# A change to a kernel

A Trainium2 kernel in raw Bass. Each change is traced through the code before it is run; then its result is given, and at the end why.

## The inputs

From the reference program:

~~~python
kernel_name = 'mk_seq_preln_d2_jaxref_r4_53f6dd'
~~~

The reference program's inputs, by name, type and shape:

~~~text
L0_attn_x: float32 [4, 1024, 256]
L0_attn_ln_w: float32 [256]
L0_attn_ln_b: float32 [256]
L0_attn_Wi: float32 [64, 256]
L0_attn_bi: float32 [64]
L0_attn_Wf: float32 [64, 256]
L0_attn_bf: float32 [64]
L0_attn_Wz: float32 [64, 256]
L0_attn_bz: float32 [64]
L0_attn_Wo: float32 [64, 256]
L0_attn_bo: float32 [64]
L0_attn_Wp: float32 [256, 64]
L0_attn_bp: float32 [256]
L0_ffn_w12: float32 [8, 1024, 256]
L0_ffn_w3: float32 [8, 256, 512]
L0_ffn_gate_w: float32 [8, 256]
L1_attn_Q: float32 [64, 256, 16]
L1_attn_K: float32 [64, 256, 16]
L1_attn_V: float32 [64, 256, 16]
L1_attn_W: float32 [256, 64, 16]
L1_ffn_gate_w: bfloat16 [32, 256]
L1_ffn_bias: float32 [32]
L1_ffn_W1: bfloat16 [32, 256, 128]
L1_ffn_W3: bfloat16 [32, 256, 128]
L1_ffn_W2: bfloat16 [32, 128, 256]
L1_ffn_sw1: bfloat16 [128, 256]
L1_ffn_sw3: bfloat16 [128, 256]
L1_ffn_sw2: bfloat16 [256, 128]
~~~

## The kernel

This version passes the check below. Parts that the changes do not touch are left out, as marked.

~~~python
from contextlib import ExitStack
import concourse.bass as bass
from concourse import mybir
F32 = mybir.dt.float32
F32R = mybir.dt.float32r
BF16 = mybir.dt.bfloat16
I32 = mybir.dt.int32
U32 = mybir.dt.uint32
ALU = mybir.AluOpType
ACT = mybir.ActivationFunctionType
AX_X = mybir.AxisListType.X
P = 128
EPS = 1e-5
# ... lines 14 to 25 left out
    def done(self, ins):
        ins.then_inc(self.sem, 1)
        self.n += 1
    def sync(self):
        at = self.base + self.n
        self.eng.wait_ge(self.sem, at if self.i is None else self.i * self.per + at)
def network(nc, x_in, a_params, w12T, w3T, gate0T, wqkT, wvT, woT, swT, bias1, ewT, out):
    B, S, D = x_in.shape
    T = B * S
    NT = T // P
    KD = D // P
# ... lines 37 to 39 left out
    NH, DQ = wqkT.shape[2], wqkT.shape[3] // 2
    N = (a_params.shape[1] - 3 * D - 4 - 2 * KD) // (4 * KD)
# ... lines 42 to 44 left out
    G = 4
    GT = G * P
    NG = T // GT
# ... lines 48 to 53 left out
    QT = S // P
    NC2 = S // 512
    ATT_SCALE = (DQ / D) / DQ
    Z_SCALE = (DQ / D) ** 0.5 * (D / DQ) ** 0.5 / NH
    x_tiles = x_in.rearrange("b (i p) d -> p (b i) d", p=P)
# ... lines 59 to 65 left out
    xT_d = nc.dram_tensor("xT3", (NG, P, KD, GT), F32).ap()
# ... lines 67 to 69 left out
    with ExitStack() as ctx:
# ... lines 71 to 91 left out
        shifts = sb("shifts", [P, NT])
# ... lines 93 to 106 left out
        X = place("X", [P, NT, D])
# ... lines 108 to 112 left out
        PS = ctx.enter_context(nc.psum_tensor("PS", [P, 8, 512], F32))
# ... lines 114 to 119 left out
        a_xT = place("a_xT", [P, KD, 2 * S])
        a_rows = [place(f"a_rows{n}", [P, G, D]) for n in range(2)]
# ... lines 122 to 125 left out
        a_par = place("a_par", [P, a_params.shape[1]])
        a_wT = a_par[:, 0:KD * 4 * N].rearrange("p (k g n) -> p k g n", k=KD, g=4)
        a_wpT = [a_par[:, KD * 4 * N + b * D:KD * 4 * N + (b + 1) * D] for b in range(2)]
        a_bp = a_par[:, KD * 4 * N + 2 * D:KD * 4 * N + 3 * D]
        a_bias = a_par[:, KD * 4 * N + 3 * D:KD * 4 * N + 3 * D + 4]
        a_lnw = a_par[:, KD * 4 * N + 3 * D + 4:KD * 4 * N + 3 * D + 4 + KD]
        a_lnb = a_par[:, KD * 4 * N + 3 * D + 4 + KD:KD * 4 * N + 3 * D + 4 + 2 * KD]
        a_xstat = place("a_xstat", [P, 2 * QT, 6])
        a_xmv = place("a_xmv", [P, 2 * QT, 2])
        a_var = place("a_var", [P, 2 * QT])
        a_rstd = [place(f"a_rstd{n}", [P, 2 * QT]) for n in range(2)]
        a_shift = [place(f"a_shift{n}", [P, 2 * QT]) for n in range(2)]
        a_tmp = place("a_tmp", [P, 2 * QT])
# ... lines 139 to 166 left out
        b_xT = [place(f"b_xT{j}", [P, KD, GT]) for j in range(2)]
# ... lines 168 to 246 left out
        r_xT = place("r_xT", [P, KD, GT])
# ... lines 248 to 268 left out
        d_sth = [place(f"d_sth{j}", [I1, GT]) for j in range(2)]
        d_sh = [place(f"d_sh{j}", [I1, GT]) for j in range(2)]
# ... lines 271 to 285 left out
        d_xT = [place(f"d_xT{g}", [P, KD, GT]) for g in range(NG)]
# ... lines 287 to 292 left out
        s_x = [sem(f"x_loaded{g}") for g in range(NG)]
# ... lines 294 to 298 left out
        s_aw = sem("a_weights_loaded")
        s_we = sem("small_weights_ready")
        s_axn = sem("a_xn_ready")
        s_atp = sem("a_xn_transposed")
        s_axT = sem("a_xT_ready")
        s_agate = sem("a_gate_ready")
        s_agev = sem("a_gate_taken")
        s_stat = sem("statistics_ready")
        s_abp = sem("a_bias_added")
# ... lines 308 to 416 left out
        def tile_of(t, n):
            return X[:, bass.ds(t + n, 1), :].rearrange("p a d -> p (a d)")
        RSQRT_STEPS = 11
        def rsqrt(dve, st, var, rstd, tmp):
            st.done(dve.tensor_scalar(tmp[:, :].bitcast(I32), var[:, :].bitcast(I32), 1, None, ALU.logical_shift_right))
            st.sync()
            st.done(dve.tensor_scalar(rstd[:, :].bitcast(I32), tmp[:, :].bitcast(I32), -1.0, float(0x5F3759DF),
                                      ALU.mult, ALU.add))
            for _ in range(3):
                st.sync()
                st.done(dve.tensor_tensor(tmp[:, :], rstd[:, :], rstd[:, :], ALU.mult))
                st.sync()
                st.done(dve.scalar_tensor_tensor(tmp[:, :], tmp[:, :], -0.5, var[:, :], ALU.mult, ALU.mult))
                st.sync()
                st.done(dve.scalar_tensor_tensor(rstd[:, :], tmp[:, :], 1.5, rstd[:, :], ALU.add, ALU.mult))
            st.sync()
# ... lines 433 to 441 left out
        def all_rstds(dve, st, t=0, n=NT):
            v = variances[:, bass.ds(t, n)]
            st.done(dve.tensor_scalar(v, v, 1.0, EPS, ALU.mult, ALU.add))
            st.sync()
            rsqrt(dve, st, v, rstds[:, bass.ds(t, n)], rstds_tmp[:, bass.ds(t, n)])
        def apply_norm(dve, t, rows, xn_ready):
            for q in range(G):
                dve.tensor_scalar(rows[:, q, :], tile_of(t, q), means[:, bass.ds(t + q, 1)], rstds[:, bass.ds(t + q, 1)],
                                  ALU.subtract, ALU.mult).then_inc(xn_ready, 1)
        def transpose_group(pe, bank, rows):
            for k in range(KD):
                for q in range(G):
                    ins = pe.transpose(PS[:, bank + k, q * P:(q + 1) * P], rows[:, q, k * P:(k + 1) * P], ident[:, :])
            return ins
# ... lines 456 to 482 left out
        FIRST_ORDER = [[f"X{k}" for k in range(KD * S // GT)]
                       + [f"M{n}" for n in range(len(CHUNKS))] + ["T"] + [f"N{n}" for n in range(4)]]
        def places(orders):
# ... lines 486 to 496 left out
        def batch_turns(b, route, nxt):
            before = list(places(FIRST_ORDER)[1])
            if route:
                for r in range(2):
                    before[r] += places(batch_order(False, True))[1][r] - places(batch_order(True, True))[1][r]
            each = places(batch_order(route, True))[1]
            assert places(FIRST_ORDER)[2] == 0 and places(batch_order(route, True))[2] == 0
            return [{name: (r, b * each[r] + (before[r] + 1 + n)) for name, (r, n) in table.items()}
                    for table in places(batch_order(route, nxt))[0]]
        def splits(b, hd=0):
            return isinstance(b, int) and b == 0 and hd < NH
        def v_split(a):
            return 2 * a + 1
        def qk_split(head):
            return head + 3 if head else 2
        def first_turns():
            return {name: (r, n + 1) for name, (r, n) in places(FIRST_ORDER)[0][0].items()}
        FIRST_V_BANK = 6
        SHARED_BANK = (3, 0)
        EARLY = 3
        def shared_bank(g):
            return SHARED_BANK[g % 2] if g < EARLY else 6
# ... lines 519 to 531 stand in the diff
                sp.dma_start(acc0[g * GT:(g + 1) * GT, :].rearrange("(q p) d -> p q d", p=P), X[:, g * G:(g + 1) * G, :]).then_inc(s_xs, 16)
            for e in range(E0):
                for k in range(KD):
                    sp.dma_start(b_w12T[:, k, e * 2 * H0:(e + 1) * 2 * H0], w12T[:, k, e * 2 * H0:(e + 1) * 2 * H0]).then_inc(s_bw, 16)
            sp.wait_ge(s_const, 2)
            sp.sem_inc(s_pass, 1)
            with sp.Fori(0, E1) as r:
                sp.dma_start(routed1[bass.ds(r * C1, C1), :].rearrange("(a p) d -> p a d", p=P), b_empty[:, :, :]).then_inc(s_dz, 16)
            for g in range(GP):
                store_x1(g)
            sp.wait_ge(s_ah, 2)
            for k in range(KH):
                sp.dma_start(b_w3T[:, k, :], w3T[:, k, :]).then_inc(s_bw3, 16)
# ... lines 545 to 549 left out
            for g in range(GP, NG):
# ... lines 551 to 569 left out
            def load_x(g):
                sp.dma_start(X[:, g * G:(g + 1) * G, :], acc0[g * GT:(g + 1) * GT, :].rearrange("(q p) d -> p q d", p=P)).then_inc(s_x[g], 16)
# ... lines 572 to 655 left out
            for b in range(1, B):
                batch_operands(b, True, b < B - 1)
            for h in range(2):
                sp.wait_ge(s_cw[h], NPAIR * 16 + (B - 1) * NPAIR * 32)
# ... lines 660 to 682 left out
            for j, (rows, loaded) in enumerate(((d_acc, s_x), (d_acc1, s_sum))):
                sp.wait_ge(s_dyst[j], 32 * (E1 // 2))
                for g in range(NG):
                    sp.dma_start(rows[:, g * G:(g + 1) * G, :],
                                 acc[j][g * GT:(g + 1) * GT, :].rearrange("(q p) d -> p q d", p=P)).then_inc(loaded[g], 16)
            sp.wait_ge(s_out, 16 * NG)
        @block.gpsimd
        def _(pool):
# ... lines 691 to 703 left out
                                           base=0, pattern=[[-1, P]], channel_multiplier=1))
            st.done(pool.affine_select(out=tri[:, :], in_=tri[:, :], compare_op=ALU.is_gt, fill=0.0,
                                       base=0, pattern=[[1, P]], channel_multiplier=-1))
            st.sync()
            pool.sem_inc(s_const, 1)
            st.done(pool.memset(b_empty[:, :, :], 0.0))
            st.done(pool.memset(b_tail[:, :], 0.0))
            st.sync()
            st.done(pool.iota(b_tail[:, TOK:TOK + 1].bitcast(U32), pattern=[[0, 1]], base=T, channel_multiplier=1))
            for a in range(C1 // P):
                st.done(pool.iota(b_empty[:, a, TOK:TOK + 1].bitcast(U32), pattern=[[0, 1]], base=T + a * P, channel_multiplier=1))
            st.sync()
            pool.sem_inc(s_const, 1)
# ... lines 717 to 723 stand in the diff
                pool.tensor_tensor(b_w12l[:, k, cols], b_w12T[:, k, cols], b_w12h[k][:, cols].bitcast(F32), ALU.subtract).then_inc(s_wpl, 1)
            for g in range(NG):
                n = g % RBUF
                pool.wait_ge(s_bslot, g + 1)
                for q in range(G):
                    for k in range(K0):
                        pool.indirect_dma_start(
                            routed0, bass.IndirectOffsetOnAxis(ap=b_slot[n][:, q, k:k + 1], axis=0),
                            b_rows[n][:, q, :], None).then_inc(s_scat[n], 16)
                if g:
                    pool.wait_ge(s_scat[(g - 1) % RBUF], (g - 1) // RBUF * (16 * G * K0) + 16 * G * K0)
                    pool.sem_inc(s_bxnf, 1)
# ... lines 736 to 739 left out
            def add_rows(n, r):
                if not (isinstance(n, int) and n == 0):
# ... lines 742 to 812 left out
            for dst, cols in ((r_gwT[:, :, :].rearrange("p k e -> p (k e)"), slice(0, KD * E1)),
                              (r_s1T[:, :, :, :].rearrange("p k a i -> p (k a i)"), slice(KD * E1, KD * E1 + KD * 2 * I1)),
                              (r_s2T[:, :], slice(KD * E1 + KD * 2 * I1, KD * E1 + KD * 2 * I1 + D))):
                pool.tensor_copy(dst, r_swb[:, cols]).then_inc(s_dcast, 1)
# ... lines 817 to 819 left out
            for b in range(1, B):
                batch_adds(b, True, b < B - 1)
# ... lines 822 to 825 left out
            def add_rows(e, half, q):
                j = q % 2
                if not (isinstance(half, int) and half == 0):
# ... lines 829 to 834 left out
            pool.wait_ge(s_dax, 16 * (NT + 2 * (C1 // P) + ZERO_PARTS))
            for q in range(EBUF):
                add_rows(q, q // 2, q)
            with pool.Fori(0, E1 // EBUF - 1) as i:
                for q in range(EBUF):
                    add_rows(i * EBUF + (q + EBUF), i * (EBUF // 2) + (EBUF // 2 + q // 2), q)
        @block.scalar
        def _(act):
            st = Steps(act, s_act)
            act.wait_ge(s_aw, 16)
            for h in range(2):
                st.done(act.activation(a_wpT[h], a_wpT[h], ACT.Copy, scale=0.5))
# ... lines 847 to 877 stand in the diff
                m = (a_fs, a_is, a_c[p])[n]
                act.activation(m[:, :], m[:, :], (ACT.Exp, ACT.Exp, ACT.Tanh)[n]).then_inc(s_aexp, 1)
            def take_xT(g):
                act.wait_ge(s_btp, g + 1)
                act.activation(b_xT[g % 2][:, :, :].rearrange("p k t -> p (k t)"),
                               PS[:, 6:8, :].rearrange("p a n -> p (a n)"), ACT.Copy).then_inc(s_bxT, 1)
            def router_exp(g):
                act.wait_ge(s_bgap, g + 1)
                act.activation(b_ex[:, :], b_gap[:, :], ACT.Exp).then_inc(s_bex, 1)
            def high_weights(k, half):
                act.wait_ge(s_bw, 16 * E0 * KD)
                for e in range(half * E0 // 2, (half + 1) * E0 // 2):
                    cols = slice(e * 2 * H0, (e + 1) * 2 * H0)
# ... lines 891 to 901 stand in the diff
            take_gates(0, 7)
            make_rows(1, 0)
            make_rows(1, 1)
            scan_exps(0, 2)
            take_gate_xT(1, 0)
            make_rows(1, 2)
            take_gate_xT(1, 1)
            make_rows(1, 3)
            take_gate_xT(1, 2)
            take_gate_xT(1, 3)
            take_gates(1, 0, 1, 2, 3)
            take_xT(0)
# ... lines 914 to 916 left out
            take_gates(1, 4, 5)
            router_exp(0)
            take_gates(1, 6, 7)
            scan_exps(1, 2)
            take_xT(1)
            for g in range(1, NG):
# ... lines 923 to 925 left out
                if g in (GP - 1, GP):
                    high_weights(1, g + 1 - GP)
# ... lines 928 to 937 left out
            def tanh_half(n, j):
                act.wait_ge(s_bh1, n + 1)
                act.activation(b_sg[:, j, :], PS[:, 2 * j, :], ACT.Tanh, scale=0.5).then_inc(s_bsg, 1)
# ... lines 941 to 943 left out
            def take_y(n, r):
                act.wait_ge(s_by, n + 1)
                act.wait_ge(s_btk, n + 3)
                if not (isinstance(n, int) and n < BY):
                    act.wait_ge(s_bst, n * 16 - 16 * (BY - 1))
                act.sem_inc(s_pass, 1)
                act.activation(b_y[:, r, :], PS[:, 6 + r % 2, 0:D], ACT.Identity, bias=zeros[:, 0:1],
                               scale=b_wt[:, r:r + 1]).then_inc(s_bye, 1)
            def tile_step(n, r):
                tanh_half(n, r % 2)
                take_hidden(n - 1, 1 - r % 2)
                if not (isinstance(n, int) and n == TILES0 - 1):
# ... lines 956 to 960 left out
            for n in range(1, BY + 1):
                tile_step(n, n % BY)
                if n <= ZERO_PARTS:
                    part = T // ZERO_PARTS
                    act.dma_start(acc[0][(n - 1) * part:n * part, :].rearrange("(q p) d -> p q d", p=P),
                                  zeros[:, :].rearrange("p (a d) -> p a d", a=1).broadcast_to([P, part // P, D])).then_inc(s_dax, 16)
# ... lines 967 to 972 left out
            take_y(TILES0 - 1, (TILES0 - 1) % BY)
            finish_stage(act, 1)
            for m in c_q2 + c_k2:
                st.done(act.activation(m[DQ:P, :], zeros[DQ:P, 0:1].broadcast_to([P - DQ, S]), ACT.Copy))
            st.sync()
            act.wait_ge(s_cset, 1)
            act.sem_inc(s_cset, 1)
            def high_qk(H, nth, h):
                act.wait_ge(s_cw[h], nth * 16 + 16)
                act.activation(c_st[h][0][:, :, :], c_stf[h][:, :, :], ACT.Copy).then_inc(s_wh, 1)
            def high_v(a):
                act.wait_ge(s_gwv, 32)
# ... lines 985 to 991 stand in the diff
                for q in range(G):
                    t = batch * QT + (g * G + q)
# ... lines 994 to 1000 stand in the diff
                for q in range(G):
                    t = g * G + q
# ... lines 1003 to 1009 stand in the diff
                    t = (NG - 2 + n) * G + q
                    act.activation(r_rows[n][:, q, 0:D], tile_of(t, 0), ACT.Identity, bias=shifts[:, t:t + 1],
                                   scale=rstds[:, t:t + 1]).then_inc(s_dxn, 1)
            def take_xT(batch, g, table):
                for k in range(KD):
                    act.wait_ge(s_ctp, batch * (KD * S // GT) + (g * KD + k + 1))
                    act.activation(c_xT[0][:, k, g * GT:(g + 1) * GT], PS[:, 2 + table[f"X{g * KD + k}"][0], :], ACT.Copy).then_inc(s_cxh, 1)
            def take_v(batch, a, table):
                for t in range(QT):
                    r = table[f"V{a * QT + t}"][0]
                    act.wait_ge(s_cv, batch * (2 * QT) + (a * QT + t + 1))
                    act.activation(c_v[:, t, a * 512:(a + 1) * 512], PS[:, 2 + r, :], ACT.Copy).then_inc(s_turn[r], 1)
# ... lines 1022 to 1025 left out
            def take_max(H, table):
                act.wait_ge(s_cmT, H + 1)
                if not (isinstance(H, int) and H == 0):
                    act.wait_ge(s_cm, H * 16)
                r = table["T"][0]
                act.activation(c_mr[:, :], PS[0:QT, 2 + r, 0:P], ACT.Copy, scale=-1.0).then_inc(s_turn[r], 1)
            def take_y(H, pair, h, c, yT):
# ... lines 1033 to 1035 left out
                for a in range(2):
                    dst = yT[h * DQ:(h + 1) * DQ, c * 512:(c + 1) * 512].rearrange("p (n a q) -> p n a q", n=2, a=2)[:, :, a, :]
                    act.activation(dst, PS[a * DQ:(a + 1) * DQ, 6 + c, 0:256].rearrange("p (n q) -> p n q", n=2),
                                   ACT.Copy).then_inc(s_cyn, 1)
            def split_hi(H, h, c, part):
                cols = slice(c * 512, (c + 1) * 512)
                act.wait_ge(s_cqk, H * NC2 + (c + 1))
                dst, src = ((c_q1[h][DQ:P, cols], PS[0:DQ, 0, :]), (c_q1[h][0:DQ, cols], PS[0:DQ, 0, :]),
                            (c_k1[h][0:DQ, cols], PS[DQ:P, 0, :]))[part]
                act.activation(dst, src, ACT.Copy).then_inc(s_cqs, 1)
            def probabilities(H, h, m):
# ... lines 1047 to 1050 left out
                act.activation(c_p[:, P_AT[h][m]:P_AT[h][m] + WIDTH[m]], PS[:, ST_BANK[m % STB], skip:skip + WIDTH[m]], ACT.Exp,
                               scale=ATT_SCALE).then_inc(s_cP, 1)
            def take_rows_xT(g, table):
                if not (isinstance(g, int) and g == 0):
# ... lines 1055 to 1059 left out
            def take_logits(g, table):
                act.wait_ge(s_dsc, g + 1)
                r = table["U2"][0]
                act.activation(r_th[:, :, :].rearrange("p g e -> p (g e)"), PS[:, 2 + r, 0:G * E1], ACT.Tanh, scale=0.5).then_inc(s_turn[r], 1)
            def head_exps(b, hp, h, nxt, route, tables):
# ... lines 1065 to 1070 left out
                def splits_hi(c, *parts):
                    for part in parts * more:
                        split_hi(H + 2, h, c, part)
# ... lines 1074 to 1122 left out
            def first_hi(H, c):
                for part in range(3):
                    split_hi(H, H, c, part)
# ... lines 1126 to 1156 left out
            for b in range(1, B):
                batch_exps(b, True, b < B - 1)
# ... lines 1159 to 1164 left out
            def last_tanh(n):
# ... lines 1166 to 1168 left out
                act.activation(r_th[:, :, :].rearrange("p g e -> p (g e)"), PS[:, n, 0:G * E1], ACT.Tanh, scale=0.5).then_inc(s_dth, 1)
            def shared_tanh(g):
# ... lines 1171 to 1173 left out
                act.activation(d_sth[g % 2][:, :], PS[:, shared_bank(g), :], ACT.Tanh, scale=0.5).then_inc(s_dst, 1)
# ... lines 1175 to 1187 left out
            def tanh_half(e, j):
                act.wait_ge(s_deh, e + (EBUF + 1))
                act.activation(d_eth[:, j, :], PS[:, 2 + j, 0:C1], ACT.Tanh, scale=0.5).then_inc(s_deth, 1)
# ... lines 1191 to 1193 left out
            def take_y(e, half, q, reused=True):
# ... lines 1195 to 1199 left out
                for a in range(C1 // P):
                    act.activation(d_y[:, q % YBUF, a, :], PS[:, 4 + q % 2, a * D:(a + 1) * D], ACT.Identity,
                                   bias=zeros[:, 0:1], scale=d_gate[:, q, a:a + 1]).then_inc(s_dye, 1)
# ... lines 1203 to 1219 left out
                if e + 4 < E1:
                    cast_weights(e + 4, (e + 4) % EBUF, (e + 4) // EBUF)
                take_y(e - 2, (e - 2) // 2, (e - 2) % EBUF, e - 2 >= YBUF)
                take_hidden(e, e % 2)
                if e in LATE:
                    shared_tanh(LATE[e])
            for e in range(E1 - 2, E1):
                take_y(e, e // 2, e % EBUF)
            for g in range(NG):
                act.wait_ge(s_x4, g + 1)
                act.dma_start(out_rows[g * GT:(g + 1) * GT, :].rearrange("(q p) d -> p q d", p=P), X[:, g * G:(g + 1) * G, :]).then_inc(s_out, 16)
        @block.vector
# ... lines 1232 to 1256 stand in the diff
                st.sync()
                st.done(dve.tensor_tensor_scan(a_m[:, 1:], lf[:, :], li[:, :], 0.0, ALU.add, ALU.max))
                st.sync()
                st.done(dve.tensor_tensor(a_fs[:, :], a_m[:, 0:S], lf[:, :], ALU.add))
                st.sync()
                st.done(dve.tensor_tensor(a_fs[:, :], a_fs[:, :], a_m[:, 1:], ALU.subtract))
                st.sync()
                dve.sem_inc(s_ascan, 1)
                st.done(dve.tensor_tensor(a_is[:, :], li[:, :], a_m[:, 1:], ALU.subtract))
                st.sync()
                dve.sem_inc(s_ascan, 1)
            def scan_cells(p):
                dve.wait_ge(s_agev, p * 8 + 6)
                dve.wait_ge(s_aexp, p * 3 + 2)
                st.done(dve.tensor_tensor(a_is[:, :], a_is[:, :], a_z[:, :], ALU.mult))
                st.sync()
                st.done(dve.tensor_tensor_scan(a_c[p][:, :], a_fs[:, :], a_is[:, :], 0.0, ALU.mult, ALU.add))
                st.sync()
                dve.sem_inc(s_ascan, 1)
            def make_h(p):
                dve.wait_ge(s_agev, p * 8 + 8)
                dve.wait_ge(s_aexp, p * 3 + 3)
                st.done(dve.scalar_tensor_tensor(a_h[p][:, :], a_o[:, :], 1.0, a_c[p][:, :], ALU.add, ALU.mult))
                st.sync()
# ... lines 1281 to 1287 stand in the diff
                    if n:
                        dve.wait_ge(s_x1, p * (2 * QT) + n)
                        st.done(dve.bn_stats(a_stat[:, n - 1, :], tile_of(p * (2 * QT), n - 1)))
            def pair_moments(p):
                dve.wait_ge(s_x1, p * (2 * QT) + 2 * QT)
                st.done(dve.bn_stats(a_stat[:, 2 * QT - 1, :], tile_of(p * (2 * QT), 2 * QT - 1)))
                collect_moments(dve, st, p * (2 * QT), 2 * QT, a_stat, a_mv)
                all_rstds(dve, st, p * (2 * QT), 2 * QT)
            def low_weights(k, e):
                dve.wait_ge(s_wh, (1 - k) * E0 + (e + 1))
                cols = slice(e * 2 * H0, (e + 1) * 2 * H0)
                dve.tensor_tensor(b_w12l[:, k, cols], b_w12T[:, k, cols], b_w12h[k][:, cols].bitcast(F32), ALU.subtract).then_inc(s_wdl, 1)
# ... lines 1300 to 1330 left out
            def place_pair(g):
# ... lines 1332 to 1340 left out
                st.done(dve.tensor_tensor(b_rows[n][:, :, GAP], b_den[:, :], b_rows[n][:, :, SECOND], ALU.subtract))
                dve.wait_ge(s_bpre, g + 1)
                pre = PS[:, 2 + g % 2, 256:256 + G * E0].rearrange("p (g e) -> p g e", g=G)
                for k in range(K0):
                    st.done(dve.tensor_tensor(b_tmp[:, :, k, :], b_oh[:, :, k, :], pre, ALU.mult))
                st.sync()
                dve.sem_inc(s_bpr, 1)
                st.done(dve.tensor_tensor(b_sum[:, :], b_sum[:, :], b_gsum[:, :], ALU.add))
                st.done(dve.tensor_reduce(b_pos[:, :, :].rearrange("p g k -> p (g k)"),
                                          b_tmp[:, :, :, :].rearrange("p g k e -> p (g k) e"), AX_X, ALU.add))
                st.sync()
                st.done(dve.scalar_tensor_tensor(b_slot[n][:, :, :], idx, float(REGION), b_pos[:, :, :], ALU.mult, ALU.add))
# ... lines 1353 to 1360 stand in the diff
            add_projections(0, range(2 * QT))
            pair_moments(0)
            rows_of(0)
            rows_of(1)
            scan_states(1)
            choose_pair(0)
            place_pair(0)
            scan_cells(1)
            rows_of(2)
            make_h(1)
            rows_of(3)
            choose_pair(1)
            place_pair(1)
# ... lines 1374 to 1379 left out
            for g in range(GP - 1, NG):
                choose_pair(g)
                if g >= GP:
                    low_weights(1, 2 * (g - GP) + 1)
                place_pair(g)
                if g < NG - 1:
                    low_weights(1, 2 * (g + 1 - GP))
# ... lines 1387 to 1433 left out
            def tile_step(n, r):
# ... lines 1435 to 1441 left out
                if not (isinstance(n, int) and n == TILES0 - 1):
                    low_rows(n + 1, 1 - j)
                if not (isinstance(n, int) and n < BY):
# ... lines 1445 to 1464 left out
            def moments(g):
                for q in range(G):
                    st.done(dve.bn_stats(stat[:, q, :], tile_of(g * G, q)))
                collect_moments(dve, st, g * G, G, stat, mv)
            def ready_rstds(t, n):
# ... lines 1470 to 1473 left out
                dve.sem_inc(s_stat, 1)
            late_var, late_rstd, late_tmp = variances[:, QT:NT], rstds[:, QT:NT], rstds_tmp[:, QT:NT]
            def late_root(n):
                st.sync()
                if n == 0:
                    st.done(dve.tensor_scalar(late_var, late_var, 1.0, EPS, ALU.mult, ALU.add))
# ... lines 1480 to 1489 left out
                else:
                    st.done(dve.scalar_tensor_tensor(shifts[:, QT:NT], means[:, QT:NT], -1.0, late_rstd, ALU.mult, ALU.mult))
                    st.sync()
                    dve.sem_inc(s_stat, 1)
            def load_moments(g):
                dve.wait_ge(s_x[g], 32)
# ... lines 1496 to 1500 left out
            def low_xT(batch, g, table):
                for k in range(KD):
                    r = table[f"X{g * KD + k}"][0]
                    dve.wait_ge(s_cxh, batch * (KD * S // GT) + (g * KD + k + 1))
                    dve.tensor_tensor(c_xT[1][:, k, g * GT:(g + 1) * GT], PS[:, 2 + r, :],
                                      c_xT[0][:, k, g * GT:(g + 1) * GT].bitcast(F32), ALU.subtract).then_inc(s_turn[r], 1)
            def split_lo(H, h, c, k):
                cols = slice(c * 512, (c + 1) * 512)
                dst, rows, hi = ((c_q2[h][0:DQ, cols], slice(0, DQ), c_q1[h]), (c_k1[h][DQ:P, cols], slice(DQ, P), c_k1[h]))[k]
                dve.wait_ge(s_cqs, H * 6 + (c * 3 + k + 2))
                dve.tensor_tensor(dst, PS[rows, 0, :], hi[0:DQ, cols].bitcast(F32), ALU.subtract).then_inc(s_cks, 1)
# ... lines 1512 to 1515 left out
            def low_v(a):
                dve.wait_ge(s_wh, 2 * E0 + v_split(a))
                cols = slice(a * 512, (a + 1) * 512)
                dve.tensor_tensor(c_wv[1][:, :, cols], c_wvf[:, :, cols], c_wv[0][:, :, cols].bitcast(F32), ALU.subtract).then_inc(s_wdl, 1)
            def maximum(H, n, table, name):
# ... lines 1521 to 1523 left out
                dst, src = c_max[:, t:t + 1], PS[:, 2 + bank, 0:w]
                dve.wait_ge(s_cS, H * len(CHUNKS) + (n + 1))
                if (t + 1) * P > (c + 1) * 512:
                    dve.tensor_reduce(dst, src, AX_X, ALU.max).then_inc(s_turn[bank], 1)
# ... lines 1528 to 1532 left out
                dve.tensor_tensor_reduce(src, src, c_maskq[:, 512 - w:512], 1.0, dst if c else BIG, ALU.add, ALU.max, dst).then_inc(s_turn[bank], 1)
# ... lines 1534 to 1546 left out
            def normalise_last(H, pair, yT):
                dve.wait_ge(s_cyn, pair * (4 * NC2) + 6 * NC2)
                for c in range(NC2):
                    cols = slice(c * 512, (c + 1) * 512)
                    dve.wait_ge(s_cD, H + (3 + c + 1))
                    dve.tensor_tensor(yT[DQ:P, cols], yT[DQ:P, cols], PS[DQ:P, 4 + c, :], ALU.mult).then_inc(s_cym, 1)
            def add_z(b, pair, units, table):
                for n in units:
                    r = table[f"Z{n}"][0]
                    dve.wait_ge(s_cz, pair * (QT // 2) + (n + 1 + QT))
                    x = X[:, bass.ds(b * QT + 2 * n, 2), :].rearrange("p a d -> p (a d)")
# ... lines 1558 to 1622 left out
            def head_steps(b, hp, h, nxt, route, tables):
# ... lines 1624 to 1632 left out
                def maxima_ahead(*chunks):
                    for n in chunks * more:
                        maximum(H + 2, n, table, "N")
# ... lines 1636 to 1697 left out
            def batch_steps(b, route, nxt):
# ... lines 1699 to 1712 left out
                else:
                    columns = ident[:, :].rearrange("p (g s) -> p g s", s=32)[:, :, 0:NC2]
                    dve.wait_ge(s_cxh, B * (KD * S // GT))
# ... lines 1716 to 1767 left out
            for n in range(4):
                maximum(1, n, first_turns(), "N")
            batch_steps(0, False, True)
            for b in range(1, B):
                batch_steps(b, True, b < B - 1)
# ... lines 1773 to 1779 left out
            def shared_add(g):
                for n in range(G // 2):
                    x = X[:, g * G + 2 * n:g * G + 2 * n + 2, :].rearrange("p a d -> p (a d)")
# ... lines 1783 to 1814 left out
            def gate_hidden(e, q, eighth, ahead):
# ... lines 1816 to 1821 left out
                if ahead:
                    low_rows(e + 2, (q + 2) % EBUF, eighth * (EBUF // 2) + (q + 2) // 2, not isinstance(e, int) or e + 2 >= EBUF)
# ... lines 1824 to 1840 left out
            for sums, loaded, count, ready in ((d_acc, s_x, 48, None), (d_acc1, s_sum, 16 * (E1 // EBUF) + 16, s_x4)):
                for g in range(NG):
                    dve.wait_ge(loaded[g], count)
                    x = X[:, g * G:(g + 1) * G, :].rearrange("p q d -> p (q d)")
                    if ready is None:
                        st.done(dve.tensor_tensor(x, x, sums[:, g * G:(g + 1) * G, :].rearrange("p q d -> p (q d)"), ALU.add))
                    else:
                        if g == 0:
                            st.sync()
                            dve.sem_inc(s_pass, 1)
                        dve.tensor_tensor(x, x, sums[:, g * G:(g + 1) * G, :].rearrange("p q d -> p (q d)"), ALU.add).then_inc(s_x4, 1)
        @block.tensor
# ... lines 1853 to 1874 stand in the diff
            def projections(p, tiles):
                pe.wait_ge(s_ah, p + 1)
                for n in tiles:
                    b, t = n // QT, n % QT
                    if n >= 2 or p:
                        pe.wait_ge(s_x1, p * (2 * QT) + (n - 1))
                    else:
                        pe.wait_ge(s_axT, GP * KD)
                    pe.matmul(PS[:, 4 + n % 2, 0:D], a_h[p][:, t * P:(t + 1) * P], a_wpT[b], start=True, stop=True).then_inc(s_ay, 1)
            def router_transposes(g):
                pe.wait_ge(s_bxn, g * G + G)
                if g:
                    pe.wait_ge(s_bxT, g)
                transpose_group(pe, 6, b_rows[g % RBUF]).then_inc(s_btp, 1)
            def router_scores(g):
# ... lines 1890 to 1892 left out
                else:
                    pe.wait_ge(s_agev, 8)
                for q in range(G):
                    for k in range(KD):
                        ins = pe.matmul(PS[:, 2 + g % 2, q * E0:(q + 1) * E0], b_xT[g % 2][:, k, q * P:(q + 1) * P], b_gwT[:, k, :],
                                        start=(k == 0), stop=(k == KD - 1))
                ins.then_inc(s_bsc, 1)
            def count_before(g):
                pe.wait_ge(s_boh, g + 1)
                for q in range(G):
                    dst = PS[:, 2 + g % 2, 256 + q * E0:256 + (q + 1) * E0]
                    pe.matmul(dst, onesb[:, :], b_sum[:, :], start=True, stop=False)
                    for r in range(q):
# ... lines 1906 to 1914 stand in the diff
                if g + 1 < GP:
                    gate_transposes(1, g + 1)
            gates(1, 0, 1, 2, 3)
            pe.wait_ge(s_gwv, 16)
            router_transposes(0)
            router_scores(0)
            gates(1, 4, 5)
            count_before(0)
            gates(1, 6, 7)
            router_transposes(1)
            router_scores(1)
            for g in range(1, NG):
# ... lines 1927 to 1942 left out
            def transpose_rows(n, half, j):
                pe.wait_ge(s_bin[j], half * 16 + 16)
                if not (isinstance(n, int) and n == 0):
# ... lines 1946 to 1995 left out
            last = TILES0 - 1
            transpose_hidden(last, last % 2)
            second_layer(last, last % 2, expert_of(last))
# ... lines 1999 to 2008 left out
            def transpose_x(batch, g, table):
                pe.wait_ge(s_cxn, batch * QT + (g + 1) * G)
                for k in range(KD):
                    r, turn = table[f"X{g * KD + k}"]
# ... lines 2013 to 2022 left out
            def values(batch, a, table, tiles=range(QT)):
# ... lines 2024 to 2027 left out
            def project(H, nth, h, step):
                c, n = step // len(parts), step % len(parts)
                w, x = parts[n]
                if step == 0 and isinstance(H, int) and H < NH:
# ... lines 2032 to 2034 left out
                if n == 0 and not (isinstance(H, int) and H * 4 + 2 * c == 0):
# ... lines 2036 to 2053 left out
            def scores_t(H, h, m):
# ... lines 2055 to 2057 left out
                q = slice(c * 512 + off - skip, (c + 1) * 512)
# ... lines 2059 to 2073 left out
            def outputs(H, nth, h, m):
# ... lines 2075 to 2079 left out
                for a in range(2):
# ... lines 2081 to 2083 left out
                    first, n = (tiles[0] - t0), len(tiles)
                    if n == 2:
                        at = P_AT[h][m] + first * P
                        moving = c_p[:, at:at + 3 * P].rearrange("p (n q) -> p n q", n=3)[:, 0:3:2, :]
                        dst = PS[a * DQ:(a + 1) * DQ, 6 + c, 0:256].rearrange("p (n q) -> p n q", n=2)
                    else:
                        moving = c_p[:, P_AT[h][m] + first * P:P_AT[h][m] + (first + 1) * P]
                        dst = PS[a * DQ:(a + 1) * DQ, 6 + c, P:2 * P]
                    ins = pe.matmul(dst, c_vh[h][:, j, :], moving, start=(j == 0), stop=(t0 == 2 + a))
# ... lines 2093 to 2129 left out
            def count_before3(g, bank):
                pe.wait_ge(s_doh, g + 1)
                for q in range(G):
                    dst = PS[:, bank, q * E1:(q + 1) * E1]
                    pe.matmul(dst, onesb[:, :], r_sum[:, :], start=True, stop=False)
                    for r in range(q):
                        pe.matmul(dst, onesb[:, :], r_ohs[:, r, :], start=False, stop=False)
                    ins = pe.matmul(dst, tri[:, :], r_ohs[:, q, :], start=False, stop=True)
                ins.then_inc(s_dpre, 1)
            def head_products(b, hp, h, nxt, route, tables):
# ... lines 2140 to 2148 left out
                def maxima_ahead(*chunks):
                    for n in chunks * more:
                        scores(H + 2, h, n, table[f"N{n}"])
# ... lines 2152 to 2205 left out
                if fetch:
                    for k in range(KD):
                        r, turn = table[f"X{KD + k}"]
# ... lines 2209 to 2276 left out
            for k in range(KD):
                r, turn = table[f"X{k}"]
# ... lines 2279 to 2283 left out
            for k in range(KD, 2 * KD):
                r, turn = table[f"X{k}"]
# ... lines 2286 to 2298 left out
            for n in range(2):
                scores(1, 1, n, table[f"N{n}"])
            first_values(15)
            for n in range(2, 4):
                scores(1, 1, n, table[f"N{n}"])
# ... lines 2304 to 2308 left out
            for b in range(1, B):
                batch_products(b, True, b < B - 1)
            pe.wait_ge(s_cks, B * NH * 4)
# ... lines 2312 to 2346 left out
            for n in (QT // 2 - 2, QT // 2 - 1):
                r, turn = batch_turns(B - 1, True, False)[NH][f"Z{n}"]
# ... lines 2349 to 2413 left out
def kernel(**inputs):
# ... lines 2415 to 2424 left out
    gates = rows(_np.stack([w.T for w in (Wf, Wi, Wz, Wo)], axis=1))
# ... lines 2426 to 2429 left out
    packed = {
        'x': x,
        'a_params': _np.concatenate([flat(gates), wp[0], wp[1], _np.tile(bp, (P, 1)), biases, rows(ln_w), rows(ln_b)], axis=1),
# ... lines 2433 to 2454 left out
~~~

## The check

Each version is built for the chip and then run in the instruction-level simulator with its race detector on. The run must end, and the outputs must be finite and agree with the reference within bounds. A version can fail by a data race, a semaphore race, a deadlock, NaN or inf, wrong values, a read of memory that it has not written, or a refusal by the build. The simulator fills memory that was never written with NaN and refuses most reads of bytes that still belong to an earlier tile.

## Change 1, to the kernel above

~~~diff
--- before.py
+++ after.py
@@ -519,13 +519,16 @@
         LATE = {4 + 5 * n: EARLY + n for n in range(NG - EARLY)}
         ZERO_PARTS = 4
         GP = 2 * S // GT
+        SCAN_GROUPS = ((0, 2, 1, 3), (0, 1, 2, 3))
+        GATES = ((0, 2, 1, 3, 4, 5, 6, 7), tuple(range(8)))
         LO_DVE = 6
         @block.sync
         def _(sp):
-            for c in range(NG):
+            for c in SCAN_GROUPS[0]:
                 sp.dma_start(X[:, c * G:(c + 1) * G, :], x_tiles[:, c * G:(c + 1) * G, :]).then_inc(s_x[c], 16)
-                if c == GP - 1:
-                    sp.dma_start(a_par[:, :], a_params).then_inc(s_aw, 16)
+            sp.dma_start(a_par[:, :], a_params).then_inc(s_aw, 16)
+            for c in range(GP, NG):
+                sp.dma_start(X[:, c * G:(c + 1) * G, :], x_tiles[:, c * G:(c + 1) * G, :]).then_inc(s_x[c], 16)
             sp.dma_start(b_gwT[:, :, :], gate0T).then_inc(s_gwv, 16)
             def store_x1(g):
                 sp.wait_ge(s_x1, (g + 1) * G)
@@ -717,7 +720,8 @@
             pool.wait_ge(s_aw, 16)
             for n in range(NT):
                 pool.wait_ge(s_axn, n + 1)
-                pool.tensor_tensor(tile_of(0, n), tile_of(0, n), a_bp, ALU.add).then_inc(s_abp, 1)
+                t = n // (2 * QT) * (2 * QT) + SCAN_GROUPS[n // (2 * QT)][n // G % GP] * G + n % G
+                pool.tensor_tensor(tile_of(0, t), tile_of(0, t), a_bp, ALU.add).then_inc(s_abp, 1)
             def low_weights(k, e):
                 pool.wait_ge(s_wh, (1 - k) * E0 + (e + 1))
                 cols = slice(e * 2 * H0, (e + 1) * 2 * H0)
@@ -847,31 +851,35 @@
             st.done(act.activation(a_hbo[:, :], a_bias[:, 3:4], ACT.Copy, scale=0.5))
             st.sync()
             act.sem_inc(s_we, 1)
-            def make_rows(p, g):
-                if p == 0 and g == 0:
-                    act.wait_ge(s_stat, 1)
-                if p == 1 and g == 0:
-                    act.wait_ge(s_stat, 2)
-                if p * GP + g >= 2:
-                    act.wait_ge(s_atp, p * GP + (g - 1))
+            def make_rows(p, i):
+                g = SCAN_GROUPS[p][i]
+                if p == 0 and i % 2 == 0:
+                    act.wait_ge(s_stat, 1 + i // 2)
+                if p == 1 and i == 0:
+                    act.wait_ge(s_stat, 3)
+                if p * GP + i >= 2:
+                    act.wait_ge(s_atp, p * GP + (i - 1))
                 for q in range(G):
                     n = g * G + q
-                    act.activation(a_rows[g % 2][:, q, :], tile_of(p * (2 * QT), n), ACT.Identity, bias=a_shift[p][:, n:n + 1],
-                                   scale=a_rstd[p][:, n:n + 1]).then_inc(s_axn, 1)
-            def take_gate_xT(p, g):
-                act.wait_ge(s_atp, p * GP + (g + 1))
+                    m = i * G + q
+                    act.activation(a_rows[i % 2][:, q, :], tile_of(p * (2 * QT), n), ACT.Identity, bias=a_shift[p][:, m:m + 1],
+                                   scale=a_rstd[p][:, m:m + 1]).then_inc(s_axn, 1)
+            def take_gate_xT(p, i):
+                g = SCAN_GROUPS[p][i]
+                act.wait_ge(s_atp, p * GP + (i + 1))
                 if p == 1:
                     act.wait_ge(s_agate, 8)
                 for k in range(KD):
-                    act.activation(a_xT[:, k, g * GT:(g + 1) * GT], PS[:, 6 - 2 * (g % 2) * (1 - p) + k, :], ACT.Identity,
+                    act.activation(a_xT[:, k, g * GT:(g + 1) * GT], PS[:, 6 - 2 * (i % 2) * (1 - p) + k, :], ACT.Identity,
                                    bias=a_lnb[:, k:k + 1], scale=a_lnw[:, k:k + 1]).then_inc(s_axT, 1)
-            def take_gates(p, *halves):
-                for n in halves:
+            def take_gates(p, *places):
+                for i in places:
+                    n = GATES[p][i]
                     g, c = n // 2, n % 2
-                    act.wait_ge(s_agate, p * 8 + (n + 1))
+                    act.wait_ge(s_agate, p * 8 + (i + 1))
                     dst = (a_lf[p], a_li[p], a_z, a_o)[g]
                     fn = (ACT.Identity, ACT.Identity, ACT.Tanh, ACT.Tanh)[g]
-                    act.activation(dst[:, c * 512:(c + 1) * 512], PS[:, n % (4, 2)[p], :], fn,
+                    act.activation(dst[:, c * 512:(c + 1) * 512], PS[:, i % (4, 2)[p], :], fn,
                                    bias=a_hbo[:, 0:1] if g == 3 else a_bias[:, g:g + 1], scale=0.5 if g == 3 else 1.0).then_inc(s_agev, 1)
             def scan_exps(p, n):
                 act.wait_ge(s_ascan, p * 3 + (n + 1))
@@ -891,11 +899,14 @@
                     act.activation(b_w12h[k][:, cols], b_w12T[:, k, cols], ACT.Copy).then_inc(s_wh, 1)
             make_rows(0, 0)
             make_rows(0, 1)
-            for g in range(GP):
-                take_gate_xT(0, g)
-                if g + 2 < GP:
-                    make_rows(0, g + 2)
-            take_gates(0, *range(6))
+            take_gate_xT(0, 0)
+            take_gate_xT(0, 1)
+            make_rows(0, 2)
+            make_rows(0, 3)
+            take_gate_xT(0, 2)
+            take_gates(0, 0)
+            take_gate_xT(0, 3)
+            take_gates(0, *range(1, 6))
             scan_exps(0, 0)
             take_gates(0, 6)
             scan_exps(0, 1)
@@ -985,7 +996,7 @@
                 cols = slice(a * 512, (a + 1) * 512)
                 act.activation(c_wv[0][:, :, cols], c_wvf[:, :, cols], ACT.Copy).then_inc(s_wh, 1)
             def make_xn(batch, g):
-                act.wait_ge(s_stat, g + 3 if isinstance(batch, int) and batch == 0 else 5)
+                act.wait_ge(s_stat, g + 4 if isinstance(batch, int) and batch == 0 else 6)
                 if g == 0 and not (isinstance(batch, int) and batch <= 1):
                     act.wait_ge(s_dxs, batch * 32 - 32)
                     act.sem_inc(s_pass, 1)
@@ -994,7 +1005,7 @@
                     act.activation(xn[g][:, q, :], tile_of(t, 0), ACT.Identity, bias=shifts[:, bass.ds(t, 1)],
                                    scale=rstds[:, bass.ds(t, 1)]).then_inc(s_cxn, 1)
             def rows_of(b, g, n):
-                act.wait_ge(s_stat, b + 5)
+                act.wait_ge(s_stat, b + 6)
                 if not (isinstance(g, int) and g < 2):
                     act.wait_ge(s_scat[n], g * (8 * G * K1) + (SCAT0 - 8 * n * G * K1))
                 act.sem_inc(s_pass, 1)
@@ -1003,7 +1014,7 @@
                     act.activation(r_rows[n][:, q, 0:D], tile_of(t, 0), ACT.Identity, bias=shifts[:, bass.ds(t, 1)],
                                    scale=rstds[:, bass.ds(t, 1)]).then_inc(s_dxn, 1)
             def last_rows(n):
-                act.wait_ge(s_stat, B + (5 + n))
+                act.wait_ge(s_stat, B + (6 + n))
                 act.wait_ge(s_scat[n], (NG - 2 + n) * (8 * G * K1) + (SCAT0 - 8 * n * G * K1))
                 act.sem_inc(s_pass, 1)
                 for q in range(G):
@@ -1232,25 +1243,27 @@
         def _(dve):
             st = Steps(dve, s_dve)
             st.done(dve.memset(a_m[:, 0:1], 0.0))
-            def x_statistics(p):
-                for n in range(2 * QT):
-                    if n % G == 0:
-                        dve.wait_ge(s_x[p * GP + n // G], 16)
-                    st.done(dve.bn_stats(a_xstat[:, n, :], tile_of(p * (2 * QT), n)))
+            def x_statistics(p, first, last):
+                part = slice(first * G, last * G)
+                for i in range(first, last):
+                    g = SCAN_GROUPS[p][i]
+                    dve.wait_ge(s_x[p * GP + g], 16)
+                    for q in range(G):
+                        st.done(dve.bn_stats(a_xstat[:, i * G + q, :], tile_of(p * (2 * QT), g * G + q)))
                 st.sync()
                 dve.memset(rtmp[:, :], 0.0)
-                for n in range(2 * QT):
+                for n in range(first * G, last * G):
                     st.done(dve.bn_aggr(a_xmv[:, n, :], a_xstat[:, n, :]))
                 st.sync()
-                st.done(dve.tensor_scalar(a_var[:, :], a_xmv[:, :, 1], 1.0 + EPS, EPS * EPS, ALU.mult, ALU.add))
-                st.sync()
-                rsqrt(dve, st, a_var, a_rstd[p], a_tmp)
-                st.done(dve.scalar_tensor_tensor(a_shift[p][:, :], a_xmv[:, :, 0], -1.0, a_rstd[p][:, :], ALU.mult, ALU.mult))
+                st.done(dve.tensor_scalar(a_var[:, part], a_xmv[:, part, 1], 1.0 + EPS, EPS * EPS, ALU.mult, ALU.add))
+                st.sync()
+                rsqrt(dve, st, a_var[:, part], a_rstd[p][:, part], a_tmp[:, part])
+                st.done(dve.scalar_tensor_tensor(a_shift[p][:, part], a_xmv[:, part, 0], -1.0, a_rstd[p][:, part], ALU.mult, ALU.mult))
                 st.sync()
                 dve.sem_inc(s_stat, 1)
             def scan_states(p):
                 lf, li = a_lf[p], a_li[p]
-                dve.wait_ge(s_agev, p * 8 + 2)
+                dve.wait_ge(s_agev, p * 8 + (3, 2)[p])
                 st.done(dve.tensor_scalar(lf[:, :], lf[:, :], -20.0, 20.0, ALU.max, ALU.min))
                 dve.wait_ge(s_agev, p * 8 + 4)
                 st.done(dve.tensor_scalar(li[:, :], li[:, :], -20.0, 20.0, ALU.max, ALU.min))
@@ -1281,7 +1294,7 @@
                 dve.sem_inc(s_ah, 1)
             def add_projections(p, tiles):
                 for n in tiles:
-                    dve.wait_ge(s_abp, p * (2 * QT) + (n + 1))
+                    dve.wait_ge(s_abp, p * (2 * QT) + (n + 1) if p else 2 * QT)
                     dve.wait_ge(s_ay, p * (2 * QT) + (n + 1))
                     dve.tensor_tensor(tile_of(p * (2 * QT), n), PS[:, 4 + n % 2, 0:D], tile_of(p * (2 * QT), n),
                                       ALU.add).then_inc(s_x1, 1)
@@ -1353,8 +1366,9 @@
                 st.sync()
                 dve.sem_inc(s_bslot, 1)
             st.done(dve.memset(b_sum[:, :], 0.0))
-            x_statistics(0)
-            x_statistics(1)
+            x_statistics(0, 0, 2)
+            x_statistics(0, 2, 4)
+            x_statistics(1, 0, 4)
             scan_states(0)
             scan_cells(0)
             make_h(0)
@@ -1853,22 +1867,23 @@
         def _(pe):
             pe.wait_ge(s_const, 1)
             pe.wait_ge(s_we, 1)
-            def gate_transposes(p, g):
-                pe.wait_ge(s_axn, p * (GP * G) + G * (g + 1))
-                if p * GP + g >= 2:
-                    pe.wait_ge(s_axT, (p * GP + (g - 1 + p)) * KD)
-                transpose_group(pe, 6 - 2 * (g % 2) * (1 - p), a_rows[g % 2]).then_inc(s_atp, 1)
-            def gates(p, *halves):
-                pe.wait_ge(s_axT, (p * GP + GP) * KD)
-                for n in halves:
+            def gate_transposes(p, i):
+                pe.wait_ge(s_axn, p * (GP * G) + G * (i + 1))
+                if p * GP + i >= 2:
+                    pe.wait_ge(s_axT, (p * GP + (i - 1 + p)) * KD)
+                transpose_group(pe, 6 - 2 * (i % 2) * (1 - p), a_rows[i % 2]).then_inc(s_atp, 1)
+            def gates(p, *places):
+                for i in places:
+                    n = GATES[p][i]
                     g, c, banks = n // 2, n % 2, (4, 2)[p]
-                    if n >= banks:
-                        pe.wait_ge(s_agev, p * 8 + (n - banks + 1))
+                    pe.wait_ge(s_axT, (p * GP + (GP if p or c else 2)) * KD)
+                    if i >= banks:
+                        pe.wait_ge(s_agev, p * 8 + (i - banks + 1))
                     elif p:
                         pe.wait_ge(s_agev, 8)
                     for b in range(2):
                         for k in range(KD):
-                            ins = pe.matmul(PS[b * N:(b + 1) * N, n % banks, :], a_wT[:, k, g, :],
+                            ins = pe.matmul(PS[b * N:(b + 1) * N, i % banks, :], a_wT[:, k, g, :],
                                             a_xT[:, k, b * S + c * 512:b * S + (c + 1) * 512],
                                             start=(k == 0), stop=(k == KD - 1))
                     ins.then_inc(s_agate, 1)
@@ -1906,9 +1921,13 @@
                         pe.matmul(dst, onesb[:, :], b_ohs[:, r, :], start=False, stop=False)
                     ins = pe.matmul(dst, tri[:, :], b_ohs[:, q, :], start=False, stop=True)
                 ins.then_inc(s_bpre, 1)
-            for g in range(GP):
-                gate_transposes(0, g)
-            gates(0, *range(8))
+            gate_transposes(0, 0)
+            gate_transposes(0, 1)
+            gates(0, 0)
+            gate_transposes(0, 2)
+            gates(0, 1)
+            gate_transposes(0, 3)
+            gates(0, *range(2, 8))
             gate_transposes(1, 0)
             for g in range(GP):
                 projections(0, range(g * 4, g * 4 + 4))
~~~

### Trace

1. The hunks, in order.
 - Tables: `SCAN_GROUPS`, `GATES`.
 - SP: X groups load in the order 0,2,1,3, then `a_par`, then GP..NG-1 (`s_x[c]`, `s_aw`).
 - Pool: the tile that receives `a_bp` is permuted (`s_axn`, `s_abp`).
 - ACT: `make_rows`, `take_gate_xT` and `take_gates` go by place (a_rows, a_xT, banks 0-7, `s_atp`, `s_axT`, `s_agate`, `s_agev`), with a new call order.
 - ACT later: `s_stat` thresholds each rise by one.
 - DVE: `x_statistics` works on ranges, `scan_states` waits for 3, `add_projections` waits for `2*QT`, and there are three statistics calls.
 - PE: `gate_transposes` and `gates` go by place, interleaved.

2. Shapes. Two 512-column halves `c` per batch and eight gate halves give S=1024, QT=8, G=4, GT=512, GP=4. `PS[:, 6:8]` against b_xT gives KD=2. `add_projections` over 2*QT tiles for p=0,1 gives NT=32 and NG=8 as the kernel uses them. `SCAN_GROUPS[n // (2*QT)]` with n up to 31 indexes 0 or 1, so it stays in bounds.

3. SP. Groups 0,2,1,3 and then 4..7 are each loaded once, each incrementing its own `s_x[c]` by 16. `a_par` still follows four groups. DVE waits for `s_x[p * GP + g]` before each group it reads: s_x[0], s_x[2], then s_x[1], s_x[3], then s_x[4..7]. The right semaphore is read for every group.

4. Statistics layout. Place i, row q writes `a_xstat[:, i * G + q, :]` from tile g*4+q. Call (0,0,2) fills columns 0..7 from groups 0 and 2; call (0,2,4) fills 8..15 from groups 1 and 3. ACT uses m=i*4+q for scale and bias, and n=g*4+q for the tile. At i=1,q=0 the column is 4 and the tile 8, the same tile DVE put there. At i=3,q=3 the column is 15 and the tile 15. For p=1 both agree trivially.

5. Does the second call overwrite values ACT is reading? ACT reads a_rstd[0] and a_shift[0] columns 0..7 after `s_stat` 1; the second call writes columns 8..15. The third writes a_rstd[1] and a_shift[1]. a_xstat, a_xmv, a_var and a_tmp are DVE-only in the printed lines, and each call ends in `st.sync()` before `s_stat` rises. `bn_aggr` follows a sync after `bn_stats`, and every dependent step in `rsqrt` has a sync. The Trainium skill's VectorE page says same-engine read-after-write is not safe without a semaphore; these syncs supply it. The `rtmp` memset carries no increment, but between successive memsets stand many later DVE instructions whose completion is waited for, and the printed statistics never read it. No unordered pair appears.

6. Are the sliced operands legal? `rsqrt` receives APs [128,8] and applies `[:, :]` and an I32 bitcast, the form `all_rstds` already feeds it. The column offset 8 is 32 bytes, aligned for fp32. This closes.

7. `s_stat` count. Three increments now come first instead of two. make_rows(0,0) waits 1, make_rows(0,2) waits 2, make_rows(1,0) waits 3. make_rows(0,1) and (0,3) follow in ACT order. make_xn batch 0 moves from 3,4 to 4,5; other batches from 5 to 6; rows_of from b+5 to b+6; last_rows from B+5+n to B+6+n. Every printed wait from make_rows(1,0) on shifts by exactly one. Any wait in an omitted line cannot be checked.

8. Pool. At n=4, ACT has completed place 1 row 0, tile 8; t = 0 + SCAN_GROUPS[0][1]*4 + 0 = 8. At n=8 t=4; n=15 gives 15; n=16 gives 16; n=31 gives 31. The wait `s_axn >= n+1` thus covers ACT's read of precisely that tile, and DVE's statistics read precedes it through `s_stat`. While Pool alters groups 0 and 2, DVE may read groups 1 and 3: disjoint tiles.

9. `add_projections(0, ...)`. Tile 4 receives its bias at abp=9, so n+1=5 would be too early. The new wait parses as `(p*16+(n+1)) if p else 16`, so p=0 demands all 16. These need only axn=16, produced by make_rows(0,3) well before `s_ah` matters, so there is no cycle. For p=1 order is natural: 17+n.

10. PE and ACT order as a schedule.
 - PE gt(0,0) at axn 4 into banks 6,7; gt(0,1) at axn 8 into 4,5. ACT takes both: axT 2, then 4.
 - PE gates(0,0): n=0, c=0, wait axT>=4, bank 0, agate=1.
 - ACT make_rows(0,2) waits atp>=1 before rewriting a_rows[0]; make_rows(0,3) waits atp>=2 for a_rows[1].
 - PE gt(0,2) waits axn 12 and axT>=2, banks 6,7, atp=3. PE gates(0,1): n=2, c=0, bank 1, agate=2.
 - ACT take_gate_xT(0,2) at atp 3, axT=6; take_gates(0,0) at agate 1.
 - PE gt(0,3) waits axn 16 and axT>=4, banks 4,5, atp=4; ACT takes it, axT=8.
 - PE places 2..7: places with c=1 wait axT>=8; place 4 waits agev>=1, place 7 waits agev>=4.
 Each waited value is produced earlier with no return edge, so a deadlock is ruled out here.

11. a_xT overlap: can gates(0,0) or (0,1) read columns being written? With c=0 they read 0:512 and 1024:1536, groups 0 and 2, which are places 0 and 1. axT>=4 covers both with KD=2. ACT then writes g=1 at 512:1024 and g=3 at 1536:2048. Disjoint. The p=1 overwrite waits agate 8.

12. PSUM banks. The skill's PSUM page makes simultaneous access by two engines to one bank and quadrant an error. While ACT reads 6,7 for place 2, PE works in bank 1 and then 4,5, which it enters only after axT 4. While ACT reads bank 0 at place 0, PE is in 1 or 4,5; it returns to bank 0 at place 4 after agev 1. projections(0) use banks 4 and 5 after `s_axT` 8, after place 3 left them. gate_transposes(1,0) into 6,7 waits axT>=8. Router scores in banks 2,3 wait agev 8.

13. Gate destinations. Places 0,1,2,3 hold n=0,2,1,3: lf low, li low, lf high, li high. PE and ACT both read `GATES[p][i]` with bank i%4. lf is whole at agev 3, and the wait is `(3, 2)[p]` = 3; li is whole at 4. z occupies places 4,5 (wait 6) and o places 6,7 (wait 8). For p=1 the table is the identity, so 8+2 stands. scan_exps(0,0) sits after six takes and needs ascan 1, which needs agev 4. This holds.

14. Names: the parameter `places` shadows the helper only inside `take_gates` and `gates`, neither of which calls it.

15. Weighing. The riskiest new accesses are the early gate matmuls on half of a_xT, closed by `(GP if p or c else 2)` times KD, and the permuted bias adds, closed by the wait for 2*QT. Arithmetic per tile is unchanged, so values should match. No fault is found; the remaining doubt is an unseen `s_stat` wait. The forecast is a pass.

Verdict before the run: it passes the check (chance of passing: 91 in 100).

### Result

The version passed the check. It also gave the right result on a Trainium2 chip.

## Why change 1 passed

A near version read memory that it had not written, or went out of bounds:

~~~text
RuntimeError: Attempt to read data for sbuf tensor shifts (id: 23) accessed memory that's uninitialized
~~~

From that version to this one:

~~~diff
--- before.py
+++ after.py
@@ -997,5 +997,5 @@
                 act.activation(c_wv[0][:, :, cols], c_wvf[:, :, cols], ACT.Copy).then_inc(s_wh, 1)
             def make_xn(batch, g):
-                act.wait_ge(s_stat, g + 3 if isinstance(batch, int) and batch == 0 else 5)
+                act.wait_ge(s_stat, g + 4 if isinstance(batch, int) and batch == 0 else 6)
                 if g == 0 and not (isinstance(batch, int) and batch <= 1):
                     act.wait_ge(s_dxs, batch * 32 - 32)
@@ -1006,5 +1006,5 @@
                                    scale=rstds[:, bass.ds(t, 1)]).then_inc(s_cxn, 1)
             def rows_of(b, g, n):
-                act.wait_ge(s_stat, b + 5)
+                act.wait_ge(s_stat, b + 6)
                 if not (isinstance(g, int) and g < 2):
                     act.wait_ge(s_scat[n], g * (8 * G * K1) + (SCAT0 - 8 * n * G * K1))
@@ -1015,5 +1015,5 @@
                                    scale=rstds[:, bass.ds(t, 1)]).then_inc(s_dxn, 1)
             def last_rows(n):
-                act.wait_ge(s_stat, B + (5 + n))
+                act.wait_ge(s_stat, B + (6 + n))
                 act.wait_ge(s_scat[n], (NG - 2 + n) * (8 * G * K1) + (SCAT0 - 8 * n * G * K1))
                 act.sem_inc(s_pass, 1)
~~~

The easiest place to break is the shared count `s_stat`. Before the change, two `x_statistics` calls raised it to 2. Now `x_statistics(0, 0, 2)`, `x_statistics(0, 2, 4)` and `x_statistics(1, 0, 4)` each end in `dve.sem_inc(s_stat, 1)`, so 3 is reached before any increment for `shifts`. These calls write `a_shift`, not `shifts`. Every later absolute threshold must therefore rise by one. `make_xn` now waits for `g + 4` in batch 0 (4 and 5) and for 6 afterwards, `rows_of` for `b + 6`, and `last_rows` for `B + (6 + n)`.

The near version differs only in these three waits. Its old `g + 3` gives 3 at g=0, already met by the third early call, so `make_xn` could run its `bias=shifts[...]` read before DVE wrote the column. The message names `shifts` as uninitialized, which fits. It names no instruction, so `make_xn(0, 0)` as the first reader is likely, not shown.

The early waits in `make_rows` (1, 2, then 3) match the three calls. The rule comes from the code: a `wait_ge` on a cumulative count identifies a producer only by how many increments precede it.

The trace in hindsight. The forecast was right. Step 7 decided it: it counted three early increments instead of two and found each printed later wait one higher, in the very lines where the near version differs. Recounted, 3 and 4 become 4 and 5, 5 becomes 6, `b + 5` becomes `b + 6`, and `B + (5 + n)` becomes `B + (6 + n)`. It did not say what a stale wait would read; the run shows it is `shifts`. Step 7 left open the `s_stat` waits in left-out lines. The passing check found no fault from them in the simulator, and the chip run gave the right result.

To carry over. When one producer call is split into two that each increment a shared cumulative semaphore, recount every later absolute `wait_ge` on it, and name the buffer that a wait one too low would let the reader touch before it is written.
